# A change to a kernel

A Trainium2 kernel in raw Bass. Each change is traced through the code before it is run; then its result is given, and at the end why.

## The inputs

From the reference program:

~~~python
kernel_name = 'mk_gps_d2_gnn_r16_9a1049'
~~~

The reference program's inputs, by name, type and shape:

~~~text
x: float32 [3125, 256]
src: int32 [100000]
dst: int32 [100000]
edge_attr_128: float32 [100000, 128]
edge_type_8: int32 [100000]
node_type_4: int32 [3125]
L0_gnn_Wn: float32 [256, 256]
L0_gnn_bn: float32 [256]
L0_gnn_We: float32 [256, 128]
L0_gnn_be: float32 [256]
L0_gnn_attn: float32 [1, 1, 256]
L0_mix_w_qkv: float32 [768, 256, 5]
L0_mix_bn_gamma: float32 [768]
L0_mix_bn_beta: float32 [768]
L0_mix_w_dw: float32 [768, 1, 5]
L0_mix_w_pw: float32 [768, 32, 1]
L0_mix_w_res: float32 [256, 512, 1]
L0_mix_b_res: float32 [256]
L0_ffn_gate_w: float32 [256, 16]
L0_ffn_gate_b: float32 [16]
L0_ffn_w1: float32 [16, 256, 512]
L0_ffn_b1: float32 [16, 512]
L0_ffn_w2: float32 [16, 512, 256]
L0_ffn_b2: float32 [16, 256]
L0_ffn_gamma: float32 [256]
L0_ffn_beta: float32 [256]
L1_gnn_k_linears: float32 [4, 256, 256]
L1_gnn_q_linears: float32 [4, 256, 256]
L1_gnn_v_linears: float32 [4, 256, 256]
L1_gnn_a_linears: float32 [4, 256, 256]
L1_gnn_relation_att: float32 [8, 4, 64, 64]
L1_gnn_relation_msg: float32 [8, 4, 64, 64]
L1_gnn_relation_pri: float32 [8, 4]
L1_gnn_skip: float32 [4]
L1_mix_w_norm1: float32 [256]
L1_mix_w_qkv: float32 [256, 768]
L1_mix_w_out: float32 [256, 256]
L1_mix_b_out: float32 [256]
L1_mix_w_norm2: float32 [256]
L1_ffn_Wg: float32 [256, 8]
L1_ffn_bg: float32 [8]
L1_ffn_W1: float32 [8, 256, 512]
L1_ffn_b1: float32 [8, 512]
L1_ffn_W2: float32 [8, 512, 256]
L1_ffn_b2: float32 [8, 256]
~~~

## The kernel

This version passes the check below. Parts that the changes do not touch are left out, as marked.

~~~python
from contextlib import ExitStack
import math
import numpy as np
import concourse.bass as bass
from concourse import mybir
F32 = mybir.dt.float32
I32 = mybir.dt.int32
U32 = mybir.dt.uint32
BF16 = mybir.dt.bfloat16
ALU = mybir.AluOpType
ACT = mybir.ActivationFunctionType
X_AX = mybir.AxisListType.X
N = 3125
P = 125
NT = 25
D = 256
E = 100000
C = 784
EP = 128 * C
QC = C // 4
NTI = EP // 512
NS = NTI + NT - 1
WROW = 2052
MS = (2 * N + 16 * 127) // 128 * 128
NTS = (N + 4 * 127) // 128
RW = 260
BIG = 1.0e30
PADN = 4000
MX = float(np.float32(0.99999))
T0 = float(0.5 * math.log((1.0 + MX) / (1.0 - MX)))
BLK = [(500 * b, min(500, N - 500 * b)) for b in range(7)]
class Eng:
    def __init__(self, engine, sem):
        self.engine, self.sem, self.n, self.seen = engine, sem, 0, {}
    def wait(self, *tokens):
        for t in tokens:
            if t is None:
                continue
            if isinstance(t, list):
                self.wait(*t)
                continue
            s, v = t
            if self.seen.get(id(s), 0) < v:
                self.seen[id(s)] = v
                self.engine.wait_ge(s, v)
    def op(self, fn, *tokens):
        self.wait(*tokens)
        self.n += 1
        fn(self.engine).then_inc(self.sem, 1)
        return (self.sem, self.n)
    def chain(self, fns, *tokens):
        t = None
        for k, fn in enumerate(fns):
            t = self.op(fn, t) if k else self.op(fn, *tokens)
        return t
    def do(self, fn, *tokens):
        self.wait(*tokens)
        fn(self.engine)
    @property
    def now(self):
        return (self.sem, self.n)
class Chan:
    def __init__(self, sem):
        self.sem, self.n = sem, 0
    def dma(self, eng, out, in_, *tokens):
        eng.wait(*tokens)
        self.n += 16
        eng.engine.dma_start(out, in_).then_inc(self.sem, 16)
        return (self.sem, self.n)
    def dma125(self, eng, out, in_, *tokens):
        self.dma(eng, out[0:112], in_[0:112], *tokens)
        return self.dma(eng, out[112:P], in_[112:P])
    @property
    def now(self):
        return (self.sem, self.n)
class Ring:
    def __init__(self, bufs):
        self.bufs, self.free, self.k = bufs, [None] * len(bufs), 0
    def take(self):
        i = self.k % len(self.bufs)
        self.k += 1
        return i, self.bufs[i], self.free[i]
def build(nc, I, out):
    ctx = ExitStack()
    with ctx:
        nsem = [0]
        def sem():
            nsem[0] += 1
            return ctx.enter_context(nc.semaphore(f"s{nsem[0]}"))
        V, A, T, G, S = (Eng(e, sem()) for e in (nc.vector, nc.scalar, nc.tensor, nc.gpsimd, nc.sync))
        ENG = [V, A, T, G, S]
        chans = []
        def chan():
            chans.append(Chan(sem()))
            return chans[-1]
        def barrier():
            every = [e.now for e in ENG if e.n] + [c.now for c in chans if c.n]
            for e in ENG:
                e.wait(every)
        WIDE = 52800
        mem = ctx.enter_context(nc.sbuf_tensor("mem", [128, WIDE], F32))
        bank = [ctx.enter_context(nc.psum_tensor(f"bank{i}", [128, 512], F32)) for i in range(8)]
        class Arena:
            def __init__(self, at):
                self.at = at
            def get(self, *dims, parts=128, dt=None):
                n = int(np.prod(dims))
                v = mem[0:parts, self.at:self.at + n]
                self.at += n
                assert self.at <= WIDE, self.at
                if dt is not None:
                    v = v.bitcast(dt)
                if len(dims) == 2:
                    v = v.rearrange("p (a b) -> p a b", b=dims[1])
                if len(dims) == 3:
                    v = v.rearrange("p (a b c) -> p a b c", b=dims[1], c=dims[2])
                return v
        def dram(name, shape, dt=F32):
            return nc.dram_tensor(name, shape, dt).ap()
        hp_d = dram("hp_d", [N, RW])
        hs_d = dram("hs_d", [EP, RW])
        rec0_d = dram("rec0_d", [EP, 2])
        rec1_d = dram("rec1_d", [EP, 5])
        kvi_d = dram("kvi_d", [EP, 1], I32)
        dst_d = dram("dst_d", [2, EP], BF16)
        sc_d = dram("sc_d", [EP + 512 * NT, 4])
        kv_d = dram("kv_d", [8 * (N + 128 * NTS), 2 * D])
        q3_d = dram("q3_d", [N + 128 * NTS, 3 * D], BF16)
        rid_d = dram("rid_d", [128 * NTS, 1], I32)
        vs_d = dram("vs_d", [512 * NS, D])
        xs_d = dram("xs_d", [MS, D])
        ys_d = dram("ys_d", [MS, D])
        def bc(ap, axis, n):
            v = ap.unsqueeze(axis)
            shape = list(v.shape)
            shape[axis] = n
            return v.to_broadcast(shape)
        def rowb(ap, off, n, parts=128):
            return bass.AP(ap.tensor, off, [[0, parts], [1, n]])
        top = Arena(0)
        ident = top.get(128)
        iota = top.get(128)
        blk = top.get(128)
        tri = top.get(128)
        hm4 = top.get(4)
        ones = top.get(128)
        JV = top.get(NS)
        REG = top.get(3, NS, dt=I32)
        SAME = top.get(NS)
        pid = top.get(1)
        mk = top.get(4, NT, parts=P)
        nid = top.get(NT, parts=P, dt=I32)
        tslI = top.get(NT, parts=P, dt=I32)
        tsrI = top.get(NT, parts=P, dt=I32)
        rid = top.get(NTS, dt=I32)
        tauI = top.get(NTS, parts=P, dt=I32)
        XAT = top.at
        X = top.get(NT, D, parts=P)
        mv = top.get(NT, 2, parts=P)
        st = top.get(NT, 6, parts=P)
        rstd = top.get(NT, parts=P)
        BASE = top.at
        c_in = chan()
        c_x = chan()
        x_v = I["x"].rearrange("(t p) d -> p t d", p=P)
        GRP = [range(g, g + 5) for g in range(0, NT, 5)]
        c_xg = [chan() for _ in GRP]
        for g, c in zip(GRP, c_xg):
            c.dma125(S, X[:, g[0]:g[-1] + 1, :], x_v[:, g[0]:g[-1] + 1, :])
        for ap, name in ((ident, "c_ident"), (iota, "c_iota"), (blk, "c_blk"), (tri, "c_tri"), (pid, "c_pid"), (nid, "c_nid"), (hm4, "c_hm4")):
            c_in.dma(S, ap, I[name])
        t_ones = V.op(lambda e: e.memset(ones, 1.0))
        def ln_begin(g, src, eps, *tokens):
            a, b = g[0], g[-1] + 1
            for t in g:
                V.op(lambda e: e.bn_stats(st[:, t, :], src[:, t, :]), *tokens)
            for t in g:
                tk = V.op(lambda e: e.bn_aggr(mv[:, t, :], st[:, t, :]), V.now)
            tk = V.op(lambda e: e.tensor_scalar(rstd[:, a:b], mv[:, a:b, 1], eps, None, ALU.add), tk)
            return A.op(lambda e: e.activation(rstd[:, a:b], rstd[:, a:b], ACT.Sqrt), tk)
        def ln_end(g, dst, src, tok):
            a, b = g[0], g[-1] + 1
            tk = V.op(lambda e: e.reciprocal(rstd[:, a:b], rstd[:, a:b]), tok)
            tk = V.op(lambda e: e.scalar_tensor_tensor(mv[:, a:b, 0], mv[:, a:b, 0], -1.0, rstd[:, a:b], ALU.mult, ALU.mult), tk)
            return [A.op(lambda e: e.activation(dst[:, t, :], src[:, t, :], ACT.Identity, bias=mv[:, t, 0:1],
                                                scale=rstd[:, t:t + 1]), tk) for t in g]
        def ln_pipe(dst, src, eps, before):
            done, late = [], None
            for g in GRP:
                for t in g:
                    tk = before(t)
                now = (g, ln_begin(g, src, eps, tk))
                if late:
                    done += ln_end(late[0], dst, src, late[1])
                late = now
            return done + ln_end(late[0], dst, src, late[1])
        s2 = Arena(BASE)
        TT = s2.get(6, N)
        HQAT = s2.at
        HQ = s2.get(2, N)
# ... lines 201 to 237 left out
        tk = V.op(lambda e: e.tensor_copy(attnCB, bc(attnC, 2, 128)), c_1.now)
# ... lines 239 to 244 left out
        for g, tk in zip(GRP, late):
# ... lines 246 to 252 left out
        def norm(t):
            ix, xn, fx = rx.take()
            xns[t] = (ix, xn, V.op(lambda e: e.tensor_scalar(xn, X[:, t, :], mv[:, t, 0:1], rstd[:, t:t + 1],
                                                             ALU.subtract, ALU.mult), trs, fx))
        def turn(t):
            ix, xn, t1 = xns.pop(t)
            ib, b, fb = rb.take()
            T.wait(c_in.now, fb, t1)
            for k in range(2):
                tp = T.op(lambda e: e.transpose(b[:, k * P:(k + 1) * P], xn[:, 128 * k:128 * k + 128], ident[0:P, 0:P]))
            rx.free[ix] = tp
            it, xt, ft = rt.take()
            rb.free[ib] = t3 = A.op(lambda e: e.activation(xt, b[:, 0:2 * P].rearrange("p (k n) -> p k n", k=2), ACT.Copy),
                                    tp, ft)
            xts[t] = (it, xt, t3)
# ... lines 268 to 283 left out
        GJ = s1t.get(NT - 1)
        GI = s1t.get(NT - 1, dt=I32)
# ... lines 286 to 288 left out
        TJ = s1t.get(NS)
# ... lines 290 to 294 left out
        def begun(j):
            return V.op(lambda e: e.tensor_scalar(under, dstF, float(P * j), None, ALU.is_lt, ALU.add,
                                                  accum_out=cnt[:, j - 1:j]), t_dst, V.now)
# ... lines 298 to 306 left out
        barrier()
        def slots(ar, hot, NE, nsl, groupI, tok):
            keep = ar.get(NE, NT, parts=P)
            cum = ar.get(NE, NT, parts=P)
# ... lines 311 to 337 left out
        def slow(fns, *tokens):
            for k, fn in enumerate(fns):
                tk = V.op(fn, *(tokens if k == 0 else (V.now,)))
                if k % 4 == 3:
                    yield
            return tk
# ... lines 344 to 391 left out
        def pass1():
# ... lines 393 to 396 left out
            late = []
            def scores(k, i, g, tg):
                rg.free[i] = [rg.free[i], G.op(lambda e: e.tensor_copy(Pt[:, 4 * k:4 * k + 4], g[:, :, D + 1]), tg)]
            for k in range(QC):
                i, g, fg = rg.take()
                G.wait(fg)
                for c in range(4):
                    cg[i].n += 16
                    G.do(lambda e, g=g, c=c, k=k, s=cg[i].sem: e.indirect_dma_start(
                        out=g[:, c, :], out_offset=None, in_=hp_d,
                        in_offset=bass.IndirectOffsetOnAxis(ap=srcI[:, 4 * k + c:4 * k + c + 1], axis=0)).then_inc(s, 16))
                rg.free[i] = cs[i].dma(S, hs_v[:, 4 * k:4 * k + 4, :], g, cg[i].now)
                late.append((k, i, g, cg[i].now))
# ... lines 410 to 421 left out
            def load(k):
                i, b, fb = re.take()
                bf = b.rearrange("p a f -> p (a f)")
                def src(p0, n):
                    return bass.AP(ea.tensor, (C * p0 + 8 * k) * 128, [[C * 128, n], [1, 1024]])
                if k < full:
                    ce[i].dma(A, bf, src(0, 128), fb, tz)
                else:
                    ce[i].dma(A, bf[0:112], src(0, 112), fb, tz)
                    ce[i].dma(A, bf[112:127], src(112, 15))
                got[k] = (i, b, ce[i].now)
# ... lines 433 to 441 left out
        def mixer0():
# ... lines 443 to 456 left out
            FX = X
# ... lines 458 to 500 left out
            def ball(t):
                ih, h0, fh = rh.take()
                hs[t] = (ih, h0, A.op(lambda e: e.activation(h0, X[:, t, :], ACT.Identity, bias=nmr[:, t:t + 1],
                                                             scale=fac[:, t:t + 1]), tk, fh))
# ... lines 505 to 520 left out
            for _ in prep:
                pass
            T.wait(tHQ)
            tn = [None] * 6
            for oc in range(6):
# ... lines 526 to 559 left out
            def squares(ps, src, k, last, tok, mine):
                i, sq, f = rsq.take()
                n = src.shape[-1]
                ta = A.op(lambda e: e.activation(sq[:, 0:n], src, ACT.Square), f, tok)
                rsq.free[i] = mine[0] = T.op(lambda e: e.matmul(ps[:, 0:n], ones, sq[:, 0:n], start=k == 0, stop=k == last), ta)
                return ta
            def factor(ps, nb, n, mine, free):
                a = A.op(lambda e: e.activation(nb[0][:, 0:n], ps[:, 0:n], ACT.Sqrt), mine, free)
                t = V.chain([
                    lambda e: e.tensor_scalar(nb[0][:, 0:n], nb[0][:, 0:n], 1e-15, None, ALU.max),
                    lambda e: e.reciprocal(nb[1][:, 0:n], nb[0][:, 0:n]),
                    lambda e: e.scalar_tensor_tensor(nb[1][:, 0:n], nb[0][:, 0:n], T0, nb[1][:, 0:n], ALU.min, ALU.mult),
                ], a)
                return a, t
            def blocks(which, SB, RD, nb, psn):
                fnorm = fnb = fO = None
                mine = [None]
                for b in which:
                    l0, n = BLK[b]
                    tb = TT[:, :, l0:l0 + n]
                    T.wait(fnorm)
                    for oc in range(6):
                        ta = A.op(lambda e: e.activation(tb[:, oc, :], tb[:, oc, :], ACT.Relu, bias=bbi[:, oc:oc + 1],
# ... lines 583 to 588 left out
                    tT = V.op(lambda e: e.tensor_tensor(tb, tb, bc(nb[1][:, 0:n], 1, 6), ALU.mult), t)
                    T.wait(fnorm)
                    for oc in range(6):
                        i, ps, f = rb.take()
# ... lines 593 to 625 left out
                    for m0 in range(0, n, P):
                        tile = (l0 + m0) // P
                        i, ps, f = rf.take()
                        T.wait(f, ta, tv, c_m.now)
                        for q in range(4):
                            T.op(lambda e: e.matmul(ps[0:P, 0:D], vs[q][:, m0:m0 + P], wres[:, q, :], start=q == 0, stop=q == 3))
# ... lines 632 to 649 left out
            XL = mem[0:P, BASE:BASE + NT * D].rearrange("p (t d) -> p t d", d=D)
# ... lines 651 to 674 left out
        def run(*gens):
            parts = [[g, n, 0] for g, n in gens]
            while parts:
                p = min(parts, key=lambda p: p[2] / p[1])
                cost = next(p[0], p)
                if cost is p:
                    parts.remove(p)
                else:
                    p[2] += cost or 1
# ... lines 684 to 767 left out
        trec = c_r.dma(S, rec0_d.rearrange("(p c) f -> p c f", p=128), rec0, tx, t)
        barrier()
        c_rid, c_rids = chan(), chan()
        rid_v = rid_d.rearrange("(p s) a -> p (s a)", p=128)
        G.wait(c_rid.dma(A, rid_v, rid))
        for t in range(NT):
            c_rids.n += 16
            G.do(lambda e: e.indirect_dma_start(
                out=rid_d, out_offset=bass.IndirectOffsetOnAxis(ap=tsrI[:, t:t + 1], axis=0),
                in_=nid[:, t:t + 1], in_offset=None).then_inc(c_rids.sem, 16))
        c_rid.dma(A, rid, rid_v, c_rids.now)
        def steps(acc, rows, rec, width, nrec, make, ar, tz, by_step):
            nb = 4
            rbuf = [ar.get(4, width) for _ in range(nb)]
            qbuf = [ar.get(4, nrec) for _ in range(nb)]
            mbuf = [ar.get(4, P) for _ in range(3)]
            dl = [ar.get(4) for _ in range(3)]
            rr, rq, rm, rdl = Ring(rbuf), Ring(qbuf), Ring(mbuf), Ring(dl)
            rp = Ring(bank[0:4])
            cr = [chan() for _ in range(nb)]
            r_v = rows.rearrange("(t p i) d -> t p (i d)", p=128, i=4)
            q_v = rec.rearrange("(t p i) f -> t p (i f)", p=128, i=4)
            last = tz
            LAG = 2
            pend = {}
            def add(g):
                ps, w, tm, ip = pend.pop(g)
                reg = V.engine.value_load(REG[0:1, 0, g:g + 1], min_val=0, max_val=NT - 1)
                a = acc[:, bass.ds(reg, 1), 0:w].rearrange("p a c -> p (a c)")
                rp.free[ip] = V.op(lambda e: e.tensor_tensor(a, a, ps[0:P, 0:w], ALU.add), tm, last)
                return rp.free[ip]
            for g in range(NS):
                i, rb_, fr = rr.take()
                _, qb_, _ = rq.take()
                S.wait(fr)
                cr[i].n += 32
                def load(e, g=g, rb_=rb_, qb_=qb_, s=cr[i].sem):
                    t = e.value_load(REG[0:1, 1, g:g + 1], min_val=0, max_val=NTI - 1)
                    src = r_v[g] if by_step else r_v[bass.ds(t, 1), :, :].rearrange("a p c -> (a p) c")
                    e.dma_start(rb_.rearrange("p i d -> p (i d)"), src).then_inc(s, 16)
                    e.dma_start(qb_.rearrange("p i f -> p (i f)"),
                                q_v[bass.ds(t, 1), :, :].rearrange("a p c -> (a p) c")).then_inc(s, 16)
                S.do(load)
                tin = cr[i].now
                im, M, fm = rm.take()
                _, dd, _ = rdl.take()
                td = V.op(lambda e, g=g, dd=dd, qb_=qb_: e.tensor_scalar(dd, qb_[:, :, 0], JV[:, g:g + 1], None,
                                                                            ALU.subtract), tin, fm)
                lhs, rhs, tv = make(M, dd, rb_, qb_, td, tin)
                ip, ps, fp = rp.take()
                T.wait(tv, tin, fp)
                for k in range(4):
                    tm = T.op(lambda e, k=k, ps=ps, lhs=lhs, rhs=rhs: e.matmul(ps[0:P, 0:rhs(k).shape[-1]], lhs[:, k, :],
                                                                               rhs(k), start=k == 0, stop=k == 3))
                rm.free[im] = tm
                rr.free[i] = tm
                pend[g] = (ps, rhs(0).shape[-1], tm, ip)
                if g >= LAG:
                    last = add(g - LAG)
            for g in range(NS - LAG, NS):
                last = add(g)
            return last
        s3 = Arena(BASE)
        Y = s3.get(NT, D, parts=P)
        acc0 = s3.get(NT, RW, parts=P)
        tz = V.op(lambda e: e.memset(acc0, 0.0))
        def make0(M, dd, rb_, qb_, td, tin):
            for k in range(4):
                tv = V.op(lambda e, k=k: e.tensor_scalar(M[:, k, :], iota[:, 0:P], dd[:, k:k + 1], qb_[:, k, 1:2],
                                                         ALU.is_equal, ALU.mult), td)
            return M, (lambda k: rb_[:, k, 0:D + 1]), tv
        last = steps(acc0, hs_d, rec0_d, RW, 2, make0, s3, tz, False)
        den = s3.get(NT, parts=P)
        t = V.chain([
            lambda e: e.tensor_scalar(den, acc0[:, :, D], 1e-16, None, ALU.add),
            lambda e: e.reciprocal(den, den),
        ], last)
        def join(m):
            t1 = V.op(lambda e: e.tensor_scalar(acc0[:, m, 0:D], acc0[:, m, 0:D], den[:, m:m + 1], 0.0, ALU.mult, ALU.max), t)
            return V.op(lambda e: e.tensor_tensor(X[:, m, :], X[:, m, :], acc0[:, m, 0:D], ALU.add), t1)
        ty = ln_pipe(Y, X, 1e-5, join)
        def experts(ar, NE, y, ty, base, wall, b2, gw, gb, func, weighted, finish, between=None):
            nsl = (2 * N + NE * 127) // 128
            acc = ar.get(NT, D, parts=P)
            wb_ = [ar.get(WROW) for _ in range(5)]
            xb = [ar.get(2, D) for _ in range(4)]
            xTb = [ar.get(2, 128) for _ in range(2)]
            hTb = [ar.get(4, 128) for _ in range(2)]
            yb = [ar.get(D) for _ in range(4)]
            gb_ = [ar.get(2, D, parts=P) for _ in range(4)]
            yTb = [ar.get(2, P) for _ in range(3)]
            b2r = ar.get(D)
            gwc = ar.get(2, NE)
            gbB = ar.get(NE)
            lg = ar.get(NT, NE, parts=P)
            gate = ar.get(NT, NE, parts=P)
            oh1 = ar.get(NT, NE, parts=P)
            oh2 = ar.get(NT, NE, parts=P)
            cm = ar.get(NT, NE, parts=P)
            mx = ar.get(NT, 8, parts=P)
            mi = ar.get(NT, 8, parts=P, dt=U32)
            mf = ar.get(NT, 8, parts=P)
            wa = ar.get(NT, parts=P)
            wb = ar.get(NT, parts=P)
            sl = ar.get(2, NT, parts=P)
            slI = ar.get(2, NT, parts=P, dt=I32)
            esI = ar.get(nsl, parts=P, dt=I32)
            gT = ar.get(NT, P)
            cs = chan()
            cs.dma(A, b2r[0:NE, :], b2)
            cs.dma(A, gwc, gw.rearrange("(k p) n -> p k n", p=128))
            cs.dma(A, gbB, rowb(gb, 0, NE))
            rt = Ring(bank[0:2])
            ry = Ring(yTb)
            yTs = {}
            def turn_y(t):
                i, b, f = rt.take()
                for k in range(2):
                    tp = T.op(lambda e: e.transpose(b[:, k * P:(k + 1) * P], y[:, t, 128 * k:128 * k + 128],
                                                    ident[0:P, 0:P]), f, ty[t])
                iy, yT, fy = ry.take()
                rt.free[i] = ta = A.op(lambda e: e.activation(
                    yT, b[:, 0:2 * P].rearrange("p (k n) -> p k n", k=2), ACT.Copy), tp, fy)
                yTs[t] = (iy, yT, ta)
            turn_y(0)
            for t in range(NT):
                if t + 1 < NT:
                    turn_y(t + 1)
                iy, yT, ta = yTs.pop(t)
                for k in range(2):
                    tm = T.op(lambda e: e.matmul(bank[2][0:P, NE * t:NE * t + NE], yT[:, k, :], gwc[:, k, :],
# ... lines 899 to 904 left out
            for t in range(NT):
                tk1 = V.op(lambda e, t=t: e.max_index(mi[:, t, :], mx[:, t, :], lg[:, t, :]), tk1)
            io = bc(iota[0:P, 0:NE], 1, NT)
            tc = V.chain([
                lambda e: e.tensor_copy(mf, mi),
                lambda e: e.tensor_tensor(oh1, io, bc(mf[:, :, 0], 2, NE), ALU.is_equal),
                lambda e: e.tensor_tensor(oh2, io, bc(mf[:, :, 1], 2, NE), ALU.is_equal),
                lambda e: e.tensor_tensor(cm, oh1, oh2, ALU.add),
            ], tk1)
            slot, ts = slots(ar, cm.rearrange("p t e -> p e t"), NE, nsl, esI, tc)
            tl = V.chain([
                lambda e: e.tensor_tensor(cm, slot.rearrange("p e t -> p t e"), oh1, ALU.mult),
                lambda e: e.tensor_reduce(sl[:, 0, :], cm, X_AX, ALU.add),
                lambda e: e.tensor_tensor(cm, slot.rearrange("p e t -> p t e"), oh2, ALU.mult),
                lambda e: e.tensor_reduce(sl[:, 1, :], cm, X_AX, ALU.add),
                lambda e: e.tensor_copy(slI, sl),
            ], ts)
            csc = chan()
            G.wait(tl, ty)
            for t in range(NT):
                for k in range(2):
                    csc.n += 16
                    G.do(lambda e, t=t, k=k: e.indirect_dma_start(
                        out=xs_d, out_offset=bass.IndirectOffsetOnAxis(ap=slI[:, k, t:t + 1], axis=0),
                        in_=y[:, t, :], in_offset=None).then_inc(csc.sem, 16))
            tsc = csc.now
            tg = tl
            if weighted:
                tk = V.op(lambda e: e.tensor_tensor(wb, mx[:, :, 1], mx[:, :, 0], ALU.subtract), tl)
                tk = A.op(lambda e: e.activation(wb, wb, ACT.Exp), tk)
                tg = V.chain([
                    lambda e: e.tensor_scalar(wa, wb, 1.0, None, ALU.add),
                    lambda e: e.reciprocal(wa, wa),
                    lambda e: e.tensor_tensor(wb, wb, wa, ALU.mult),
                    lambda e: e.tensor_tensor(oh1, oh1, bc(wa, 2, NE), ALU.mult),
                    lambda e: e.tensor_tensor(oh2, oh2, bc(wb, 2, NE), ALU.mult),
                ], tk)
            tg = V.op(lambda e: e.tensor_tensor(gate, oh1, oh2, ALU.add), tg)
            rg2 = Ring(bank[5:8])
            tgT = []
            for t in range(NT):
                i, b, f = rg2.take()
                tp = T.op(lambda e, t=t, b=b: e.transpose(b[0:NE, 0:P], gate[:, t, :], ident[0:P, 0:P]), tg, f)
                rg2.free[i] = A.op(lambda e, t=t, b=b: e.activation(gT[0:NE, t, :], b[0:NE, 0:P], ACT.Copy), tp)
                tgT.append(rg2.free[i])
            for t in range(NT):
                i, b, f = rg2.take()
                tm = T.op(lambda e, t=t, b=b: e.matmul(b[0:P, 0:D], gT[0:NE, t, :], b2r[0:NE, :], start=True,
                                                       stop=True), tgT[t], f)
                rg2.free[i] = tacc = V.op(lambda e: e.tensor_tensor(acc[:, t, :], b[0:P, 0:D], base[:, t, :], ALU.add), tm, ty)
            rw, rx, rxT, rh, ryb = Ring(wb_), Ring(xb), Ring(xTb), Ring(hTb), Ring(yb)
            cw = [chan() for _ in wb_]
            cx = [chan() for _ in xb]
            cy = [chan() for _ in yb]
            rbt, rb1, rb2 = Ring(bank[0:2]), Ring(bank[2:5]), Ring(bank[5:8])
            rbt.free = [T.now, T.now]
            rb1.free = [T.now, ts, tl]
            rb2.free = rg2.free
            xs_v = xs_d[0:128 * nsl, :].rearrange("(s p) d -> p s d", p=128)
            S.wait(ts)
            xt, wt, got, done = {}, {}, {}, {}
            def fetch(s):
                i, w, f = rw.take()
                S.wait(f)
                reg = S.engine.value_load(esI[0:1, s:s + 1], min_val=0, max_val=NE - 1)
                wt[s] = (i, w, cw[i].dma(S, w, wall[bass.ds(reg, 1), :, :].rearrange("a p c -> (a p) c")))
            def rows(s):
                i, x_, f = rx.take()
                n = min(2, nsl - s)
                got[s] = got[s + 1] = (i, x_, cx[i].dma(S, x_[:, 0:n, :], xs_v[:, s:s + n, :], f, tsc))
            def turn(s):
                i, x_, tin = got.pop(s)
                ib, b, f = rbt.take()
                for k in range(2):
                    tp = T.op(lambda e: e.transpose(b[:, 128 * k:128 * k + 128], x_[:, s % 2, 128 * k:128 * k + 128], ident),
                              tin, f)
                rx.free[i] = tp
                it, x_T, ft = rxT.take()
                rbt.free[ib] = tv = V.op(lambda e: e.tensor_copy(x_T, b[:, 0:256].rearrange("p (k n) -> p k n", k=2)), tp, ft)
                xt[s] = (it, x_T, tv)
            def first(s):
                it, x_T, tv = xt.pop(s)
                iw, w, tw = wt[s]
                ib, b, f = rb1.take()
                ih, h, fh = rh.take()
                for c in range(4):
                    for q in range(2):
                        tm = T.op(lambda e: e.matmul(b[:, 128 * c:128 * c + 128], w[:, 512 * q + 128 * c:512 * q + 128 * c + 128],
                                                     x_T[:, q, :], start=q == 0, stop=q == 1), tv, tw, f)
                rxT.free[it] = tm
                for c in range(4):
                    ta = A.op(lambda e: e.activation(h[:, c, :], b[:, 128 * c:128 * c + 128], func,
                                                     bias=w[:, 2048 + c:2049 + c]), tm, fh)
                rb1.free[ib] = ta
                return ih, h, ta
            def second(s, ih, h, ta):
                iw, w, tw = wt.pop(s)
                ib, b, f = rb2.take()
                for c in range(4):
                    tm = T.op(lambda e: e.matmul(b[:, 0:D], h[:, c, :], w[:, 1024 + D * c:1024 + D * c + D], start=c == 0,
                                                 stop=c == 3), ta, f)
                rh.free[ih] = rw.free[iw] = tm
                iy, o, fy = ryb.take()
                rb2.free[ib] = tv = V.op(lambda e: e.tensor_copy(o, b[:, 0:D]), tm, fy)
                done[s] = (iy, o, tv)
            def store(s):
                iy, o, tv = done.pop(s)
                ryb.free[iy] = cy[iy].dma(S, ys_d[128 * s:128 * s + 128, :], o, tv)
            for s in range(3):
                fetch(s)
            rows(0)
            rows(2)
            turn(0)
            late = None
            for s in range(nsl):
                if s >= 2:
                    store(s - 2)
                if s + 3 < nsl:
                    fetch(s + 3)
                if s % 2 == 0 and s + 4 < nsl:
                    rows(s + 4)
                if s + 1 < nsl:
                    turn(s + 1)
                now = first(s)
                if late:
                    second(s - 1, *late)
                late = now
            second(nsl - 1, *late)
            store(nsl - 2)
            store(nsl - 1)
            if between:
                between()
            rg = Ring(gb_)
            cg = [chan() for _ in gb_]
            G.wait(ryb.free)
            for t in range(NT):
                i, g, f = rg.take()
                G.wait(f)
                for k in range(2):
                    cg[i].n += 16
                    G.do(lambda e: e.indirect_dma_start(
                        out=g[:, k, :], out_offset=None, in_=ys_d,
                        in_offset=bass.IndirectOffsetOnAxis(ap=slI[:, k, t:t + 1], axis=0)).then_inc(cg[i].sem, 16))
                tv = tacc
                for k, wk in ((0, wa), (1, wb)):
                    if weighted:
                        tv = V.op(lambda e: e.scalar_tensor_tensor(acc[:, t, :], g[:, k, :], wk[:, t:t + 1], acc[:, t, :],
                                                                   ALU.mult, ALU.add), cg[i].now, tv, tg)
                    else:
                        tv = V.op(lambda e: e.tensor_tensor(acc[:, t, :], acc[:, t, :], g[:, k, :], ALU.add), cg[i].now, tv)
                rg.free[i] = tv
                if t % 5 == 4:
# ... lines 1057 to 1065 left out
        RA = [high.get(2, 1024) for _ in range(2)]
# ... lines 1067 to 1075 left out
        LWAT = BASE + NT * D + C + NT * 3 * D // 2
        LW = [mem[:, LWAT + 2048 * k:LWAT + 2048 * k + 2048].rearrange("p (k n) -> p k n", k=2) for k in range(3)]
        def early_weights():
            for m, name in enumerate(("k_lin", "q_lin", "v_lin")):
                for kc in range(2):
                    c_l.dma(S, LW[m][:, kc, :].rearrange("p (t n) -> p t n", t=4),
                            I[name][:, 128 * kc:128 * kc + 128, :].rearrange("t p n -> p t n"), T.now, A.now)
        first, second = {}, {}
        tyl = []
        def out0(k, acc):
            g, a, b = GRP[k], GRP[k][0], GRP[k][-1] + 1
            tk = V.op(lambda e: e.reciprocal(rstd[:, a:b], rstd[:, a:b]), first.pop(k))
            for t in g:
                t1 = V.op(lambda e: e.scalar_tensor_tensor(acc[:, t, :], acc[:, t, :], mv[:, t, 0:1], gam[0:P, :],
                                                           ALU.subtract, ALU.mult), tk, c_f.now)
                t1 = V.op(lambda e: e.scalar_tensor_tensor(acc[:, t, :], acc[:, t, :], rstd[:, t:t + 1], bet[0:P, :],
                                                           ALU.mult, ALU.add), t1)
                t1 = V.op(lambda e: e.tensor_tensor(X[:, t, :], X[:, t, :], acc[:, t, :], ALU.add), t1)
            second[k] = ln_begin(g, X, 1e-5, t1)
        def finish0(k, acc, tok):
            first[k] = ln_begin(GRP[k], acc, 1e-5, tok)
            if k >= 1:
                out0(k - 1, acc)
            if k >= 2:
                tyl.extend(ln_end(GRP[k - 2], Y, X, second.pop(k - 2)))
            if k == len(GRP) - 1:
                out0(k, acc)
                tyl.extend(ln_end(GRP[k - 1], Y, X, second.pop(k - 1)))
                tyl.extend(ln_end(GRP[k], Y, X, second.pop(k)))
# ... lines 1105 to 1108 left out
        for t in range(NT):
            csc.n += 16
            G.wait(tyl[t])
            G.do(lambda e: e.indirect_dma_start(
                out=xs_d, out_offset=bass.IndirectOffsetOnAxis(ap=tslI[:, t:t + 1], axis=0),
                in_=Y[:, t, :], in_offset=None).then_inc(csc.sem, 16))
        tsc = csc.now
        barrier()
        g1 = Arena(BASE)
        XN = g1.get(NT, D, parts=P)
# ... lines 1119 to 1136 left out
        tk = V.op(lambda e: e.tensor_scalar(priB, priB, 0.125, None, ALU.mult), c_l.now)
# ... lines 1138 to 1176 left out
        def rows(s):
            i, x_, f = rxb.take()
            n = min(2, NTS - s)
            got[s] = got[s + 1] = (i, x_, cx[i].dma(S, x_[:, 0:n, :], xs_v[:, s:s + n, :], f, tsc))
        def turn(s):
            nonlocal ft
            i, x_, tin = got.pop(s)
            for k in range(2):
                tp = T.op(lambda e: e.transpose(bank[0][:, 128 * k:128 * k + 128], x_[:, s % 2, 128 * k:128 * k + 128], ident),
                          tin, ft)
            rxb.free[i] = tp
            ix, xt, fx = rx.take()
            ft = A.op(lambda e: e.activation(xt, bank[0][:, 0:256].rearrange("p (k n) -> p k n", k=2), ACT.Copy), tp, fx)
            xts[s] = (ix, xt, ft)
        def typed(s):
# ... lines 1192 to 1209 left out
            t1 = rr.free[ir] = V.op(lambda e: e.tensor_tensor(o[:, 2, :], r_, o[:, 1, :], ALU.subtract), t1)
            G.wait(t1)
            c_q[iq].n += 16
            G.do(lambda e: e.indirect_dma_start(
                out=q3_d, out_offset=bass.IndirectOffsetOnAxis(ap=rid[:, s:s + 1], axis=0),
                in_=o.rearrange("p s d -> p (s d)"), in_offset=None).then_inc(c_q[iq].sem, 16))
            rqo.free[iq] = c_q[iq].now
        def turn2(s):
            nonlocal fkt
            ik, kv, tkv = kvs.pop(s)
            for c in range(4):
                tp = T.op(lambda e: e.transpose(bank[3][:, 128 * c:128 * c + 128], kv[:, 128 * c:128 * c + 128], ident), tkv, fkt)
            rkv.free[ik] = tp
            it, kt, f = rk.take()
            fkt = A.op(lambda e: e.activation(kt, bank[3][:, :].rearrange("p (k n) -> p k n", k=4), ACT.Copy), tp, f)
            kts[s] = (it, kt, fkt)
        def relate(s):
# ... lines 1227 to 1243 left out
            rk.free[it] = tm
            G.wait(tev)
            c_kv[io].n += 16
            G.do(lambda e: e.indirect_dma_start(
                out=kv_v, out_offset=bass.IndirectOffsetOnAxis(ap=rid[:, s:s + 1], axis=0),
                in_=ko.rearrange("p r d -> p (r d)"), in_offset=None).then_inc(c_kv[io].sem, 16))
            ro.free[io] = c_kv[io].now
        rows(0)
# ... lines 1252 to 1273 left out
        JP = s6.get(NS)
# ... lines 1275 to 1278 left out
        def pass2():
# ... lines 1280 to 1295 left out
            def load(g):
                i, ki, f1 = ri.take()
                i2, dr, f2 = rd.take()
                S.wait(f1, f2)
                t = S.engine.value_load(REG[0:1, 1, g:g + 1], min_val=0, max_val=NTI - 1)
                ci[i].dma(S, ki, kvi_v[bass.ds(t, 1), :, :].rearrange("a p c -> (a p) c"))
                inp[g] = (i, ki, i2, dr, ci[i].dma(S, dr[0:2, :], dst_v[bass.ds(t, 1), :, :].rearrange("a k e -> (a k) e")))
            def spread(g):
                ii, ki, i2, dr, tin = inp[g]
                tbs[g] = rd.free[i2] = T.op(lambda e: e.matmul(bank[7][0:P, :], one2[0:2, 0:P], dr[0:2, :], start=True,
                                                               stop=True), tin, fbc, tjp)
# ... lines 1307 to 1320 left out
            def score(g):
# ... lines 1322 to 1338 left out
                scs[g] = tsc
            def store(g):
                t = S.engine.value_load(REG[0:1, 2, g:g + 1], min_val=0, max_val=NTI + NT - 1)
                c_sc.dma(S, sc_v[bass.ds(t, 1), :, :].rearrange("a p c -> (a p) c"), SCg[:, g, :], scs.pop(g))
# ... lines 1343 to 1345 left out
            for g in range(NS):
# ... lines 1347 to 1355 left out
                i, kv, f = rk.take()
                G.wait(f, tin)
                for c in range(4):
                    cg[i].n += 16
                    G.do(lambda e: e.indirect_dma_start(
                        out=kv[:, c, :], out_offset=None, in_=kv_d[0:8 * N, :],
                        in_offset=bass.IndirectOffsetOnAxis(ap=ki[:, c:c + 1], axis=0)).then_inc(cg[i].sem, 16))
                ri.free[ii] = cg[i].now
                kvs[g] = (i, kv, cg[i].now)
# ... lines 1365 to 1377 left out
        def mixer1():
# ... lines 1379 to 1384 left out
            HM = XN
# ... lines 1386 to 1404 left out
            def rms(src, tok):
                for t in range(NT):
                    a = A.op(lambda e, t=t: e.activation(jk, src[:, t, :], ACT.Square, accum_out=sso[:, t:t + 1]), tok, A.now)
                t_ = V.op(lambda e: e.tensor_scalar(r1, sso, 1.0 / D, 1e-6, ALU.mult, ALU.add), a)
                a = A.op(lambda e: e.activation(r1, r1, ACT.Sqrt), t_)
                return V.op(lambda e: e.reciprocal(r1, r1), a)
# ... lines 1411 to 1522 left out
        SC = s7.get(C, 4)
# ... lines 1524 to 1533 left out
        def make1(M, dd, rb_, qb_, td, tin):
            i, w, f = rvw.take()
            t1 = V.op(lambda e: e.tensor_tensor(M, bc(iota[:, 0:P], 1, 4), bc(dd, 2, P), ALU.is_equal), td)
            t2 = A.op(lambda e: e.activation(w[:, :, D:RW], qb_[:, :, 1:5], ACT.Copy), tin, f)
            tv = [E_.op(lambda e: e.tensor_tensor(w[:, i0:i1, 0:D].rearrange("p i (h d) -> p i h d", h=4),
                                                  rb_[:, i0:i1, :].rearrange("p i (h d) -> p i h d", h=4),
                                                  bc(qb_[:, i0:i1, 1:5], 3, 64), ALU.mult), tin, f)
                  for E_, i0, i1 in ((G, 0, 3), (V, 3, 4))]
            rvw.free[i] = (T.sem, T.n + 4)
            return M, (lambda k: w[:, k, :]), [t1, t2, tv]
        last = steps(acc1, vs_d, rec1_d, D, 5, make1, s7, tz, True)
        den = s7.get(NT, 4, parts=P)
        AL = s7.get(2, 1024)
# ... lines 1547 to 1563 left out
        rm = Ring(bank[0:4])
        T.wait(last)
        ats = {}
        def pre(m):
            i, a_, f = rg.take()
            t1 = V.op(lambda e: e.tensor_tensor(
                a_.rearrange("p (h d) -> p h d", h=4), acc1[:, m, 0:D].rearrange("p (h d) -> p h d", h=4),
                bc(den[:, m, :], 2, 64), ALU.mult), t, f)
            return i, a_, t1
        def turn_a(m, i, a_, t1):
            ib, b, fb = rb.take()
            for k in range(2):
                tp = T.op(lambda e: e.transpose(b[:, k * P:(k + 1) * P], a_[:, 128 * k:128 * k + 128], ident[0:P, 0:P]),
                          t1, fb)
            rg.free[i] = tp
            it, at, ft = rt.take()
            ta = A.op(lambda e: e.activation(at, b[:, 0:2 * P].rearrange("p (k n) -> p k n", k=2), ACT.Copy), tp, ft)
            rb.free[ib] = ta
            ats[m] = (it, at, ta)
# ... lines 1583 to 1597 left out
        def both(m):
            nxt = pre(m + 2) if m + 2 < NT else None
            tv = post(m)
            if nxt:
                turn_a(m + 2, *nxt)
            return tv
        turn_a(0, *pre(0))
        turn_a(1, *pre(1))
        Y = mem[0:P, BASE:BASE + NT * D].rearrange("p (t d) -> p t d", d=D)
# ... lines 1607 to 1611 left out
        def finish1(k, acc, tok):
            a, b = GRP[k][0], GRP[k][-1] + 1
            c_o.dma125(S, out_v[:, a:b, :], acc[:, a:b, :], tok)
        experts(f1, 8, Y, ty, X, I["f1_w"], I["f1_b2"], I["f1_gw"], I["f1_gb"], ACT.Gelu, False, finish1)
        S.wait(c_o.now)
        barrier()
def kernel(**a):
    import concourse.bacc as bacc
    from concourse.bass_utils import run_bass_kernel_spmd
    def arr(v):
        return np.ascontiguousarray(np.asarray(v))
    a = {k: np.asarray(v) for k, v in a.items()}
    def edges(v, fill):
        w = np.full(EP, fill, v.dtype)
        w[:E] = v
        return w.reshape(128, C)
    def experts(w1, b1, w2):
        n = len(w1)
        return np.concatenate([w1.reshape(n, 2, 128, 512).transpose(0, 2, 1, 3).reshape(n, 128, 1024),
                               w2.reshape(n, 4, 128, D).transpose(0, 2, 1, 3).reshape(n, 128, 1024),
                               b1.reshape(n, 4, 128).transpose(0, 2, 1)], 2)
    perm = np.array([96 * (b % 8) + 32 * (b // 8) + i for b in range(24) for i in range(32)])
    p = np.arange(128)
    feeds = {
        "x": a["x"], "src": edges(a["src"], 0), "dst": edges(a["dst"], PADN), "etype": edges(a["edge_type_8"], 0),
        "edge_attr": a["edge_attr_128"], "ntype": a["node_type_4"].reshape(NT, P).T,
        "c_ident": np.eye(128, dtype=np.float32),
        "c_nid": np.arange(N, dtype=np.int32).reshape(NT, P).T,
        "c_pid": p[:, None].astype(np.float32), "c_tri": (p[:, None] < p[None, :]).astype(np.float32),
        "c_iota": np.tile(np.arange(128, dtype=np.float32), (128, 1)),
        "c_blk": (p[:, None] // 32 == p[None, :] // 32).astype(np.float32),
        "c_hm4": (p[:, None] // 32 == np.arange(4)[None, :]).astype(np.float32),
        "c_steps": np.tile(np.arange(NS, dtype=np.float32), (128, 1)),
        "WnT": a["L0_gnn_Wn"].T, "bn": a["L0_gnn_bn"],
        "WeB": np.concatenate([a["L0_gnn_We"], a["L0_gnn_be"][:, None]], 1),
        "attn": a["L0_gnn_attn"].reshape(D), "attnC": a["L0_gnn_attn"].reshape(2, 128).T,
        "w_qkv": a["L0_mix_w_qkv"][perm][:, :, 2].T,
        "bn_gamma": a["L0_mix_bn_gamma"][perm].reshape(6, 128).T, "bn_beta": a["L0_mix_bn_beta"][perm].reshape(6, 128).T,
        "w_dw": a["L0_mix_w_dw"][perm][:, 0, 2].reshape(6, 128).T,
        "w_pw": a["L0_mix_w_pw"][perm].reshape(6, 4, 32, 32).transpose(1, 3, 0, 2),
        "w_res": a["L0_mix_w_res"][:, :, 0].T, "b_res": a["L0_mix_b_res"],
        "f0_gw": a["L0_ffn_gate_w"], "f0_gb": a["L0_ffn_gate_b"], "f0_w": experts(a["L0_ffn_w1"], a["L0_ffn_b1"], a["L0_ffn_w2"]),
# ... lines 1654 to 1665 left out
    for name, v in feeds.items():
        v = arr(v)
        arrays["in_" + name] = v
        ins[name] = nc.dram_tensor("in_" + name, v.shape, mybir.dt.from_np(v.dtype), kind="ExternalInput").ap()
    out = nc.dram_tensor("out_0", (N, D), F32, kind="ExternalOutput").ap()
# ... lines 1671 to 1674 left out
~~~

## The check

Each version is built for the chip and then run in the instruction-level simulator with its race detector on. The run must end, and the outputs must be finite and agree with the reference within bounds. A version can fail by a data race, a semaphore race, a deadlock, NaN or inf, wrong values, a read of memory that it has not written, or a refusal by the build. The simulator fills memory that was never written with NaN and refuses most reads of bytes that still belong to an earlier tile.

## Change 1, to the kernel above

~~~diff
--- before.py
+++ after.py
@@ -129,7 +129,8 @@
         rid_d = dram("rid_d", [128 * NTS, 1], I32)
         vs_d = dram("vs_d", [512 * NS, D])
         xs_d = dram("xs_d", [MS, D])
-        ys_d = dram("ys_d", [MS, D])
+        ys_d = dram("ys_d", [2 * N + MS, D])
+        rie_d = dram("rie_d", [MS, 1], I32)
         def bc(ap, axis, n):
             v = ap.unsqueeze(axis)
             shape = list(v.shape)
@@ -149,7 +150,7 @@
         SAME = top.get(NS)
         pid = top.get(1)
         mk = top.get(4, NT, parts=P)
-        nid = top.get(NT, parts=P, dt=I32)
+        nid = top.get(2, NT, parts=P, dt=I32)
         tslI = top.get(NT, parts=P, dt=I32)
         tsrI = top.get(NT, parts=P, dt=I32)
         rid = top.get(NTS, dt=I32)
@@ -774,7 +775,7 @@
             c_rids.n += 16
             G.do(lambda e: e.indirect_dma_start(
                 out=rid_d, out_offset=bass.IndirectOffsetOnAxis(ap=tsrI[:, t:t + 1], axis=0),
-                in_=nid[:, t:t + 1], in_offset=None).then_inc(c_rids.sem, 16))
+                in_=nid[:, 0, t:t + 1], in_offset=None).then_inc(c_rids.sem, 16))
         c_rid.dma(A, rid, rid_v, c_rids.now)
         def steps(acc, rows, rec, width, nrec, make, ar, tz, by_step):
             nb = 4
@@ -849,11 +850,16 @@
         def experts(ar, NE, y, ty, base, wall, b2, gw, gb, func, weighted, finish, between=None):
             nsl = (2 * N + NE * 127) // 128
             acc = ar.get(NT, D, parts=P)
-            wb_ = [ar.get(WROW) for _ in range(5)]
+            wb_ = [ar.get(WROW) for _ in range(4)]
             xb = [ar.get(2, D) for _ in range(4)]
             xTb = [ar.get(2, 128) for _ in range(2)]
             hTb = [ar.get(4, 128) for _ in range(2)]
-            yb = [ar.get(D) for _ in range(4)]
+            yb = [ar.get(D) for _ in range(16)]
+            ride = ar.get(nsl, dt=I32)
+            spare = ar.get(nsl)
+            sr = ar.get(2, NT, parts=P)
+            hf = ar.get(2, NT, parts=P)
+            srI = ar.get(2, NT, parts=P, dt=I32)
             gb_ = [ar.get(2, D, parts=P) for _ in range(4)]
             yTb = [ar.get(2, P) for _ in range(3)]
             b2r = ar.get(D)
@@ -872,11 +878,17 @@
             sl = ar.get(2, NT, parts=P)
             slI = ar.get(2, NT, parts=P, dt=I32)
             esI = ar.get(nsl, parts=P, dt=I32)
-            gT = ar.get(NT, P)
+            gTb = [ar.get(P) for _ in range(3)]
             cs = chan()
             cs.dma(A, b2r[0:NE, :], b2)
             cs.dma(A, gwc, gw.rearrange("(k p) n -> p k n", p=128))
             cs.dma(A, gbB, rowb(gb, 0, NE))
+            tk = V.op(lambda e: e.tensor_scalar(spare, ones[:, 0:nsl], pid, float(nsl), ALU.mult, ALU.mult))
+            tk = V.op(lambda e: e.tensor_tensor(spare, spare, iota[:, 0:nsl], ALU.add), tk)
+            tk = V.op(lambda e: e.tensor_scalar(ride, spare, float(2 * N), None, ALU.add), tk)
+            rie_v = rie_d[0:128 * nsl, :].rearrange("(p s) a -> p (s a)", p=128)
+            cri, cris = chan(), chan()
+            tri_ = cri.dma(A, rie_v, ride, tk)
             rt = Ring(bank[0:2])
             ry = Ring(yTb)
             yTs = {}
@@ -919,6 +931,13 @@
                 lambda e: e.tensor_reduce(sl[:, 1, :], cm, X_AX, ALU.add),
                 lambda e: e.tensor_copy(slI, sl),
             ], ts)
+            tsr = V.chain([
+                lambda e: e.tensor_scalar(srI, slI, 7, None, ALU.arith_shift_right),
+                lambda e: e.tensor_copy(hf, srI),
+                lambda e: e.scalar_tensor_tensor(sr, hf, -128.0, sl, ALU.mult, ALU.add),
+                lambda e: e.scalar_tensor_tensor(sr, sr, float(nsl), hf, ALU.mult, ALU.add),
+                lambda e: e.tensor_copy(srI, sr),
+            ], tl)
             csc = chan()
             G.wait(tl, ty)
             for t in range(NT):
@@ -928,6 +947,13 @@
                         out=xs_d, out_offset=bass.IndirectOffsetOnAxis(ap=slI[:, k, t:t + 1], axis=0),
                         in_=y[:, t, :], in_offset=None).then_inc(csc.sem, 16))
             tsc = csc.now
+            G.wait(tsr, tri_)
+            for t in range(NT):
+                for k in range(2):
+                    cris.n += 16
+                    G.do(lambda e: e.indirect_dma_start(
+                        out=rie_d[0:128 * nsl, :], out_offset=bass.IndirectOffsetOnAxis(ap=srI[:, k, t:t + 1], axis=0),
+                        in_=nid[:, k, t:t + 1], in_offset=None).then_inc(cris.sem, 16))
             tg = tl
             if weighted:
                 tk = V.op(lambda e: e.tensor_tensor(wb, mx[:, :, 1], mx[:, :, 0], ALU.subtract), tl)
@@ -941,17 +967,25 @@
                 ], tk)
             tg = V.op(lambda e: e.tensor_tensor(gate, oh1, oh2, ALU.add), tg)
             rg2 = Ring(bank[5:8])
-            tgT = []
+            rgt = Ring(gTb)
+            gts = {}
+            def turn_g(t):
+                i, b, f = rg2.take()
+                ig, gt, fg = rgt.take()
+                tp = T.op(lambda e: e.transpose(b[0:NE, 0:P], gate[:, t, :], ident[0:P, 0:P]), tg, f)
+                rg2.free[i] = A.op(lambda e: e.activation(gt[0:NE, :], b[0:NE, 0:P], ACT.Copy), tp, fg)
+                gts[t] = (ig, gt, rg2.free[i])
+            turn_g(0)
             for t in range(NT):
+                if t + 1 < NT:
+                    turn_g(t + 1)
+                ig, gt, ta = gts.pop(t)
                 i, b, f = rg2.take()
-                tp = T.op(lambda e, t=t, b=b: e.transpose(b[0:NE, 0:P], gate[:, t, :], ident[0:P, 0:P]), tg, f)
-                rg2.free[i] = A.op(lambda e, t=t, b=b: e.activation(gT[0:NE, t, :], b[0:NE, 0:P], ACT.Copy), tp)
-                tgT.append(rg2.free[i])
-            for t in range(NT):
-                i, b, f = rg2.take()
-                tm = T.op(lambda e, t=t, b=b: e.matmul(b[0:P, 0:D], gT[0:NE, t, :], b2r[0:NE, :], start=True,
-                                                       stop=True), tgT[t], f)
+                rgt.free[ig] = tm = T.op(lambda e: e.matmul(b[0:P, 0:D], gt[0:NE, :], b2r[0:NE, :], start=True, stop=True),
+                                         ta, f, cs.now)
                 rg2.free[i] = tacc = V.op(lambda e: e.tensor_tensor(acc[:, t, :], b[0:P, 0:D], base[:, t, :], ALU.add), tm, ty)
+            A.wait(cris.now)
+            trd = cri.dma(A, ride, rie_v)
             rw, rx, rxT, rh, ryb = Ring(wb_), Ring(xb), Ring(xTb), Ring(hTb), Ring(yb)
             cw = [chan() for _ in wb_]
             cx = [chan() for _ in xb]
@@ -1009,7 +1043,12 @@
                 done[s] = (iy, o, tv)
             def store(s):
                 iy, o, tv = done.pop(s)
-                ryb.free[iy] = cy[iy].dma(S, ys_d[128 * s:128 * s + 128, :], o, tv)
+                G.wait(tv, trd)
+                cy[iy].n += 16
+                G.do(lambda e: e.indirect_dma_start(
+                    out=ys_d, out_offset=bass.IndirectOffsetOnAxis(ap=ride[:, s:s + 1], axis=0),
+                    in_=o, in_offset=None).then_inc(cy[iy].sem, 16))
+                ryb.free[iy] = cy[iy].now
             for s in range(3):
                 fetch(s)
             rows(0)
@@ -1036,15 +1075,11 @@
                 between()
             rg = Ring(gb_)
             cg = [chan() for _ in gb_]
-            G.wait(ryb.free)
+            ys_v = ys_d[0:2 * N, :].rearrange("(k t p) d -> t p k d", k=2, p=P)
+            S.wait(ryb.free)
             for t in range(NT):
                 i, g, f = rg.take()
-                G.wait(f)
-                for k in range(2):
-                    cg[i].n += 16
-                    G.do(lambda e: e.indirect_dma_start(
-                        out=g[:, k, :], out_offset=None, in_=ys_d,
-                        in_offset=bass.IndirectOffsetOnAxis(ap=slI[:, k, t:t + 1], axis=0)).then_inc(cg[i].sem, 16))
+                cg[i].dma125(S, g, ys_v[t], f)
                 tv = tacc
                 for k, wk in ((0, wa), (1, wb)):
                     if weighted:
@@ -1636,7 +1671,7 @@
         "x": a["x"], "src": edges(a["src"], 0), "dst": edges(a["dst"], PADN), "etype": edges(a["edge_type_8"], 0),
         "edge_attr": a["edge_attr_128"], "ntype": a["node_type_4"].reshape(NT, P).T,
         "c_ident": np.eye(128, dtype=np.float32),
-        "c_nid": np.arange(N, dtype=np.int32).reshape(NT, P).T,
+        "c_nid": np.arange(2 * N, dtype=np.int32).reshape(2, NT, P).transpose(2, 0, 1),
         "c_pid": p[:, None].astype(np.float32), "c_tri": (p[:, None] < p[None, :]).astype(np.float32),
         "c_iota": np.tile(np.arange(128, dtype=np.float32), (128, 1)),
         "c_blk": (p[:, None] // 32 == p[None, :] // 32).astype(np.float32),
~~~

### Trace

1. Hunks in order.
- `ys_d` grows to `[2N+MS, D]`; new DRAM `rie_d [MS,1]` I32.
- `nid` becomes `[P,2,NT]`; the `rid_d` scatter reads `nid[:,0,t]`.
- Arena: `wb_` 5→4, `yb` 4→16, new `ride, spare, sr, hf, srI`; `gT` replaced by three `gTb`.
- V fills `spare`, `ride`; channels `cri, cris`; `ride`→`rie_v`.
- V chain `tsr` builds `srI`.
- G scatters `nid` into `rie_d` on `cris`.
- `turn_g` interleaves transposes and bias matmuls on `bank[5:8]`; `rie_v`→`ride` (`trd`).
- `store` becomes a G indirect scatter through `ride`.
- The final gather becomes `dma125` on S from `ys_v`.
- `c_nid` feed becomes shape (125,2,25).

2. The ring `wb_` with four slots. Issue order: `fetch(0..2)` take slots 0,1,2, all with `f=None`. In trip s, `fetch(s + 3)` is written before `second(s - 1, *late)`, and `second` is the only writer of `rw.free`: `rh.free[ih] = rw.free[iw] = tm`.
- s=0: `fetch(3)`, slot 3, `f=None`; `first(0)`; no `second`.
- s=1: `fetch(4)`. Slot is 4%4=0. `second(0)` comes later in this trip, so `rw.free[0]` is still `None`.
With five slots, `fetch(4)` took fresh slot 4, and `fetch(5)` at s=2 took slot 0 after `second(0)` had run at s=1. In general `fetch(s+3)` reused the slot of step s-2, already released. With four it reuses the slot of step s-1, whose release is written later in the same trip.

3. Does any other wait on S order `fetch(4)` behind the TensorE reads of slot 0? S issues, in order: `S.wait(ts)`, `fetch(0..2)`, `rows(0)`, `rows(2)` (wait `tsc`), `fetch(3)`, `rows(4)`, `fetch(4)`. `rows` takes `xb` slots 0,1,2 with `f=None`, so no T token is waited. `S.wait(f)` with `None` does nothing, and `cw[i].dma(S, w, wall[...])` carries no token. `ts` and `tsc` precede the loop. So the write into `wb_[0]` has no order against:
- the earlier DMA of `fetch(0)` into the same bytes, on the same `cw[0]`, which S never waits for; the Trainium skill, "DMA: Bandwidth & Descriptors", states that DMAs from one queue are not ordered and that completion is not FIFO;
- `first(0)` matmuls reading `w[:, 0:1024]` and activations reading `w[:, 2048+c]`;
- `second(0)` matmuls reading `w[:, 1024:2048]`.
Moving `store` off S removed `cy[iy].dma(S, ..., tv)`, but that began at s=2 and never covered `fetch(4)`. The write-after-write and write-after-read conflicts on `wb_[0]` stand on every schedule.

4. A second consequence on `cw[0]`. `fetch(0)` returns (cw0,16), `fetch(4)` returns (cw0,32), and both may be in flight. `T.wait` on 16 in `first(0)` can then be met by a mix of increments from both DMAs. The same page warns of exactly this for two DMAs in flight on one semaphore. Timing: `fetch(0)` is issued before S waits on `tsc` (50 scatters on G), so its increments most likely land long before `fetch(4)` is issued, yet no wait by S proves it. The overlapping write is issued with the DMA and its increment follows at completion, so the memory conflict comes first.

5. Middle and last trips. NE=16 gives nsl=(6250+2032)//128=64; NE=8 gives (6250+1016)//128=56. At s=5, `fetch(8)` takes slot 0 with `rw.free[0]` = token of `second(0)`, while slot 0 holds step 4's weights that `second(4)` has yet to read. The token is one round stale. The last fetch, `fetch(63)` at s=60, slot 3, waits on `second(55)` while step 59 still uses it. The fault repeats in every trip from s=1.

6. Space. Words removed: 2052 (`wb_`) + 3125 (`gT`) = 5177. Added: 12×256=3072 (`yb`) + 64+64 + 3×50 + 375 = 3725; `nid` adds 25 to `BASE`. Net in `experts` is -1427. The arenas placed from `BASE` move up by 25 words; some of their totals rest on left-out lines.

7. Semaphores. Per `experts` call: +2 (`cri, cris`), +12 (`cy`), -1 (`cw`) = +13, so +26 in all, against the 256 on the core, of which some are reserved. The existing total depends on left-out lines; a refusal here is possible but not shown.

8. New V instructions. `spare = ones*pid*nsl`, plus `iota[:, 0:nsl]` (nsl≤128), plus 2N: `ride[p,s] = 6250+p·nsl+s`, maximum 6250+8191=14441 < 6250+MS, with MS=8282//128·128=8192. `ones`, `pid`, `iota` were written before the first `barrier()`. Are the first writes of `spare` and `ride` ordered against earlier users of those arena bytes? They carry no token, and the first `experts` call and the arena lines of both calls are left out; the neighbouring `cs.dma(A, b2r...)` is tokenless too, which does not settle it. For `arith_shift_right` on I32 with 7, "DVE: scalar operands, raw-bit mode, write accounting and state across instructions" describes shifts and says immediates are raw patterns in bit mode; how the builder encodes the integer is not stated. If accepted, `hf=slot>>7`, `sr=(slot-128·hf)·nsl+hf`, maximum 127·64+63=8191, inside `rie_d[0:128*nsl]`.

9. `rie_d` chain. `tri_` waits on `tk`; G waits `tsr, tri_` before scattering; `A.wait(cris.now)` precedes `trd`. `cri` goes 16 then 32; the second DMA follows `cris`, which follows G's wait on 16, so they do not overlap. `store` waits `trd`. In the second call, the rewrite of `rie_d` follows a `barrier()`. This chain is closed by `G.wait(tsr, tri_)` and `A.wait(cris.now)`.

10. Index meaning. `nid[p,k,t] = kN+125t+p` lands at row (slot%128)·nsl+slot//128, read back as `ride[slot%128, slot//128]`. `store(s)` sends row p of `o` to `ys_d[ride[p,s]]`; unused slots go to distinct rows ≥2N. `ys_v[t][p,k]` is row kN+125t+p. `nid[:,0,t]` equals the old values. All 2N rows are written if slots are distinct, which is decided in `slots`, left out.

11. `turn_g`. Takes on `rg2`: transpose 0 (bank5), transpose 1 (bank6), matmul 0 (bank7), transpose 2 (bank5, waits A copy 0), matmul 1 (bank6, waits A copy 1), transpose 3 (bank7, waits `tacc` 0). Each free token is set before reuse. `gTb`: `turn_g(3)` at t=2 takes slot 0, freed at t=0 by `rgt.free[ig] = tm`. Sound through t=24.

12. `yb` and the tail. `second(s)` waits `ryb.free`, set by `store(s-16)` many trips earlier. `S.wait(ryb.free)` covers the last count of all 16 channels. `dma125` adds 32 to `cg[i]`, and V waits `cg[i].now` after both parts; `f` guards reuse of `g`. The removed `G.wait(f)` is replaced by the token `f`.

13. Weighing. The certain fault is step 3: `fetch(4)` rewrites `wb_[0]` with no wait on the earlier DMA or on `first(0)`/`second(0)`. The mixed count on `cw[0]` arises from the same DMA and ranks second. A build refusal (semaphore count, shift encoding, shifted arenas) would come earlier but is not shown by the printed lines. The forecast is a data race on `wb_[0]` in the first `experts` call.

Verdict before the run: it fails with a data race (chance of passing: 3 in 100).

### Result

The version failed with a data race.

~~~text
RaceCondition: Single-core race (core 0)
WRITE(mem) without proper synchronization with prior op WRITE(mem) that updates s46 to 16, but this WRITE only waited on s46 >= 0. Both are SDMA packets (numbered per (queue, engine) ring, over the whole run, in the order their producers registered them): prior is packets on HWDGE queue of SP (qSPDynamicHW) engines 0,1,2,3,4,5,6,7,8,9,10,11,12,13,14,15 (#717 on engine 0); current is packets on HWDGE queue of SP (qSPDynamicHW) engines 0,1,2,3,4,5,6,7,8,9,10,11,12,13,14,15 (#724 on engine 0): same ring (engine 0), but no packet from #717 up to (not including) #724 carries DMB or WB, and a bit on [cut]
Prior Instruction I-20163 :  SP DMACopy out=[dt.float32@mem_set+21938:[[52800, 128], [1, 2052]], R64[SP_bcreg0_lo:SP_bcreg0_hi]] in=[dt.float32@in_f0_w_set:R[SP_tmp_20161][[2052, 128], [1, 2052]], R64[SP_bcreg0_lo:SP_bcreg0_hi]] queue=qSPDynamicHW mode=Copy oob_is_err=True cce_op=AluOpType.bypass single_packet=False ant_dge_precooked=True  update:S[s46]+=16
Current Instruction I-20248 :  SP DMACopy out=[dt.float32@mem_set+21938:[[52800, 128], [1, 2052]], R64[SP_bcreg0_lo:SP_bcreg0_hi]] in=[dt.float32@in_f0_w_set:R[SP_tmp_20246][[2052, 128], [1, 2052]], R64[SP_bcreg0_lo:SP_bcreg0_hi]] queue=qSPDynamicHW mode=Copy oob_is_err=True cce_op=AluOpType.bypass single_packet=False ant_dge_precooked=True  update:S[s46]+=16
  Fil
~~~

## Trying a fix

Step 3 of the trace found this fault. The message shows SP packets #717 and #724 writing the same [128, 2052] range at mem_set+21938, `wb_` slot 0, both updating s46; the second waited only on s46 >= 0. A repair must write `second(s - 1, *late)` before `fetch(s + 3)`, keeping four slots.

~~~diff
--- before.py
+++ after.py
@@ -1059,6 +1059,4 @@
                 if s >= 2:
                     store(s - 2)
-                if s + 3 < nsl:
-                    fetch(s + 3)
                 if s % 2 == 0 and s + 4 < nsl:
                     rows(s + 4)
@@ -1068,4 +1066,6 @@
                 if late:
                     second(s - 1, *late)
+                if s + 3 < nsl:
+                    fetch(s + 3)
                 late = now
             second(nsl - 1, *late)
~~~

`fetch(4)` now waits for the last matmul of `second(0)`, which follows the loaded weights and the bias reads; the same holds each round, and for both calls. No wait cycle appears: step s-1 needs no later fetch. Counts and space stay unchanged. The main risk is a fault hidden behind this one, likely in the second call, where `spare` and `ride` are first written without a token and the arena lines are left out. Chance of passing: 82 in 100.

The patched version passed the check.

The run confirms that placing the fetch below `second` ends the race; the patched version was not run on a chip. It cures the fault. It gives up overlap: each fetch that reuses a slot, and all that S issues behind it, now waits for `second(s - 1)`. No other printed ring needs it.

The cause says "A repair must write `second(s - 1, *late)` before `fetch(s + 3)`"; keeping that order and fetching two steps ahead would also do. The forecast says "`spare` and `ride` are first written without a token"; the write of `ride` waits on `tk`.

## Why change 1 failed

The rule, from the Trainium skill, "DMA: Bandwidth & Descriptors": a shared queue does not order two writes, so the issuer waits on the first DMA's semaphore; in this kernel the issuer waits on the token of an instruction that followed that wait. With five slots, the first reuse was `fetch(5)` at s=2, after `second(0)`.

A chip would be harmed too (not run): by the code, step 4's weights can land while `first(0)` or `second(0)` reads slot 0.

The trace in hindsight. Steps 2 and 3 decided it, and both hold. Step 5's "repeats in every trip from s=1" is false: with nsl=64 the last fetch is at s=60, so the fault spans trips 1 to 60. Step 5's NE=16 rested on a left-out call; steps 6, 7, 8 and 10 leaned on left-out lines. Step 6's "Net in `experts` is -1427" includes the 25 words of `nid`, which lie outside `experts`; with nsl=64 the words of `experts` itself change by 3725 - 5177 = -1452. Step 8's "They carry no token" is false for `ride`, whose write waits on `tk`. The build accepted the space, the 26 added semaphores and the shift. The patched version keeps `spare`, `ride`, `srI` and the index mapping, which settles those in the simulator only. Step 4's mixed count on `cw[0]` and step 5's stale token are gone from the patched version, where each reuse waits on `second(s - 1)`.

To carry over. When a ring loses a buffer but keeps its prefetch distance, run the loop to the first wrap and check that the line setting that slot's free token is written before the `take()` that reads it.
